# A change to a kernel

A Trainium2 kernel in Tile for eight cores. Each change is traced through the code before it is run; then its result is given, and at the end why.

## The inputs

From the reference program:

~~~python
kernel_name = 'mk_xattn_seq_d2_seqx_r2_c2e7a7'
~~~

The reference program's inputs, by name, type and shape, before any split over the cores:

~~~text
x: bfloat16 [16, 256, 2048]
ctx_4096: bfloat16 [16, 256, 2048]
mask_Bx1x4096_ff1: bfloat16 [16, 1, 2048]
L0_xattn_Wq: bfloat16 [256, 256]
L0_xattn_bq: bfloat16 [256]
L0_xattn_Wk: bfloat16 [256, 256]
L0_xattn_bk: bfloat16 [256]
L0_xattn_Wv: bfloat16 [256, 256]
L0_xattn_bv: bfloat16 [256]
L0_xattn_Wo: bfloat16 [256, 256]
L0_xattn_bo: bfloat16 [256]
L0_xattn_gn_w: bfloat16 [256]
L0_xattn_gn_b: bfloat16 [256]
L1_xattn_W_in: bfloat16 [768, 256]
L1_xattn_b_in: bfloat16 [768]
L1_xattn_W_out: bfloat16 [256, 256]
L1_xattn_b_out: bfloat16 [256]
~~~

## The kernel

This version passes the check below.

~~~python
import concourse.bass as bass
from concourse import mybir
from concourse.libnrt import PhysicalAddress, get_dma_mask_from_physical, logical_to_physical_core_id
from concourse.masks import make_identity
I32 = mybir.dt.int32
BF = mybir.dt.bfloat16
F32 = mybir.dt.float32
AF = mybir.ActivationFunctionType
ALU = mybir.AluOpType
AX = mybir.AxisListType
ET = mybir.EngineType
PSUM = bass.MemoryType.PSUM
CORES = ("core_a", "core_b", "hbm")
L = 2048
EPS = 1e-5
NEG = -1e30
LIMIT = 75.0
def input_shard_spec():
    return {"x": (CORES, None, None), "ctx_4096": (CORES, None, None),
            "mask_Bx1x4096_ff1": (CORES, None, None)}
def kernel(tc, ins, outs):
    nc = tc.nc
    out = outs[0]
    with (
        tc.tile_pool(name="const", bufs=1) as cp,
        tc.tile_pool(name="land_dram", bufs=1, space=bass.MemoryType.DRAM) as dp,
        tc.tile_pool(name="mm", bufs=3, space=PSUM) as pmm,
        tc.tile_pool(name="gr", bufs=1, space=PSUM) as pgr,
        tc.tile_pool(name="sc", bufs=1, space=PSUM) as psc,
        tc.tile_pool(name="av", bufs=1, space=PSUM) as pav,
    ):
        K = Kern(tc, nc, ins, out, cp, pmm, psc, pav)
        K.pgr = pgr
        with tc.tile_pool(name="land", bufs=1) as lp, tc.tile_pool(name="main", bufs=1) as mp:
            K.mp = mp
            K.loads()
            land = {}
            for r in range(1, 8):
                for k in range(4):
                    if r >= 6 and k < 2 or (r, k) == (5, 0):
                        land[r, k] = dp.tile([128, L], BF, name=f"land{r}_{k}")
                    else:
                        land[r, k] = lp.tile([128, L], BF, name=f"land{r}_{k}")
            with tc.collective(replica_groups=[list(range(8))], shared_outs=[t[:] for t in land.values()], sems=28) as cc:
                K.cc, K.land = cc, land
                with tc.manual_schedule(engines={ET.PE, ET.Activation, ET.DVE, ET.Pool}):
                    K.run()
class Kern:
    def __init__(self, tc, nc, ins, out, cp, pmm, psc, pav):
        self.tc, self.nc, self.ins, self.out = tc, nc, ins, out
        self.cp, self.pmm, self.psc, self.pav = cp, pmm, psc, pav
        self.nmm, self.gram_done = 0, False
    def mm(self, shape, dt=F32):
        self.nmm += 1
        if self.gram_done and self.nmm % 4 == 0:
            return self.pgr.tile(shape, dt, name="pg", tag="pg")
        return self.pmm.tile(shape, dt, name="mm", tag="mm")
    def t(self, shape, dt, tag, bufs=1):
        return self.mp.tile(shape, dt, name=tag, tag=tag, bufs=bufs)
    def loads(self):
        nc, cp, ins = self.nc, self.cp, self.ins
        ld = nc.sync.dma_start
        self.B, self.C, self.xo = [dict(), dict()], {}, []
        self.make_consts()
        for b in range(2):
            B = self.B[b]
            B["y"] = self.t([128, 2, L], BF, "y", 2)
            B["xo"] = [self.t([128, L], BF, f"xo{j}", 2) for j in range(2)]
            self.xo.append(B["xo"])
            B["acc"] = self.t([128, 48], F32, "acc", 2)
            B["st"] = self.t([128, 32], F32, "st", 2)
            B["bd"] = self.t([128, 4], F32, "bd", 2)
            B["yT"] = {}
        self.offs, tot = {}, 0
        order = ("L1_xattn_b_in", "L0_xattn_bq", "L0_xattn_bk", "L0_xattn_bv", "L0_xattn_bo", "L0_xattn_gn_w", "L1_xattn_b_out")
        for nm in order:
            self.offs[nm] = tot
            tot += ins[nm].shape[0]
        self.vec = cp.tile([1, tot], BF, name="vec")
        def ctx(b, n):
            sl = slice(512 * n, 512 * n + 512)
            ld(out=self.B[b]["y"][:, :, sl], in_=ins["ctx_4096"][b, :, sl].rearrange("(t p) l -> p t l", p=128))
        def weight(pool, nm, nb):
            w = pool.tile([128, nb, 256], BF, name="n" + nm, tag="n" + nm)
            ld(out=w[:], in_=ins[nm].rearrange("(t p) c -> p t c", p=128))
            return w
        def vecload(nm):
            n, o = ins[nm].shape[0], self.offs[nm]
            ld(out=self.vec[0:1, o:o + n], in_=ins[nm].rearrange("(o n) -> o n", o=1))
        win = self.win = self.t([128, 6, 256], BF, "win")
        ld(out=win[:], in_=ins["L1_xattn_W_in"].rearrange("(t p) c -> p t c", p=128))
        ctx(0, 0)
        vecload("L1_xattn_b_in")
        for n in range(1, 4):
            ctx(0, n)
        self.nat = {nm: weight(self.mp, nm, 2) for nm in ("L0_xattn_Wk", "L0_xattn_Wq")}
        vecload("L0_xattn_bq")
        vecload("L0_xattn_bk")
        for nm in ("L0_xattn_Wo", "L1_xattn_W_out"):
            self.nat[nm] = weight(self.mp, nm, 2)
        self.Wv0 = weight(cp, "L0_xattn_Wv", 2)
        for j in range(2):
            ld(out=self.xo[0][j][:], in_=ins["x"][0, 128 * j:128 * j + 128, :])
        for nm in ("L0_xattn_bv", "L0_xattn_bo", "L0_xattn_gn_w", "L1_xattn_b_out"):
            vecload(nm)
        self.mrows = self.t([32, 128], BF, "mrows")
        ld(out=self.mrows[:], in_=ins["mask_Bx1x4096_ff1"].rearrange("b o (t p) -> (b o t) p", p=128))
        for n in range(4):
            ctx(1, n)
        for j in range(2):
            ld(out=self.xo[1][j][:], in_=ins["x"][1, 128 * j:128 * j + 128, :])
    def make_consts(self):
        nc, cp = self.nc, self.cp
        self.zero = cp.tile([128, 512], BF, name="zero")
        nc.vector.memset(self.zero[:], 0.0)
        self.ident = cp.tile([128, 128], BF, name="ident")
        make_identity(nc, self.ident[:])
        self.one = cp.tile([1, 128], BF, name="one")
        nc.vector.memset(self.one[:], 1.0)
        self.ones32 = cp.tile([128, 128], F32, name="ones32")
        nc.vector.memset(self.ones32[:], 1.0)
        self.avg = cp.tile([128, 128], F32, name="avg")
        nc.vector.memset(self.avg[:], 1.0 / (256.0 * L))
        self.negm = cp.tile([128, 128], F32, name="negm")
        nc.vector.memset(self.negm[:], NEG)
        for j in range(4):
            nc.vector.memset(self.negm[32 * j:32 * j + 32, 32 * j:32 * j + 32], 0.0)
        self.mhalf = cp.tile([128, 2], F32, name="mhalf")
        nc.vector.memset(self.mhalf[:], -0.5)
        self.vt = [cp.tile([128, 4, 8, 33], BF, name=f"v{i}") for i in range(2)]
        for v in self.vt:
            nc.gpsimd.memset(v[:, :, :, 32:33], 1.0)
        self.yTt = [cp.tile([128, 4, 258], BF, name=f"yT{i}") for i in range(2)]
        for v in self.yTt:
            nc.gpsimd.memset(v[:, :, 256:257], 1.0)
        self.hm, self.onesb = cp.tile([128, 4], BF, name="hm"), cp.tile([128, 128], BF, name="onesb")
        nc.gpsimd.memset(self.hm[:], 0.0)
        for r in range(4):
            nc.gpsimd.memset(self.hm[32 * r:32 * r + 32, r:r + 1], 1.0)
        nc.gpsimd.memset(self.onesb[:], 1.0)
        nc.scalar.activation(self.mhalf[:, 0:1], self.ones32[:, 0:1], AF.Copy, scale=-0.5)
    def trw(self, dst, srcs):
        nc = self.nc
        ps = self.mm([128, 2, 512], BF)
        n = 0
        for src, blks in srcs:
            for bk in blks:
                for ct in range(2):
                    nc.tensor.transpose(ps[:, ct, 128 * n:128 * n + 128], src[:, bk, 128 * ct:128 * ct + 128], self.ident[:])
                n += 1
        nc.vector.tensor_copy(dst[:, 0, :], ps[:, 0, 0:128 * n])
        nc.scalar.copy(dst[:, 1, :], ps[:, 1, 0:128 * n])
    def setup_in(self):
        nc, cp = self.nc, self.cp
        self.WinT = cp.tile([128, 2, 768], BF, name="WinT")
        self.trw(self.WinT[:, :, 0:512], [(self.win, range(4))])
        self.trw(self.WinT[:, :, 512:768], [(self.win, range(4, 6))])
        self.cols = cp.tile([128, 10], F32, name="cols")
        ps = self.pav.tile([128, 2, 512], F32, name="av", tag="av")[:, 0, :]
        for j in range(2):
            nc.tensor.matmul(ps[:, j:j + 1], self.vec[0:1, 128 * j:128 * j + 128], self.one[0:1, 0:1], start=True, stop=True)
        nc.vector.tensor_copy(self.cols[:, 0:2], ps[:, 0:2])
    def setup_qk(self):
        cp = self.cp
        self.WqkT = cp.tile([128, 2, 512], BF, name="WqkT")
        self.trw(self.WqkT[:], [(self.nat["L0_xattn_Wq"], range(2)), (self.nat["L0_xattn_Wk"], range(2))])
        self.bkL = cp.tile([1, 256], F32, name="bkL")
        ak = self.offs["L0_xattn_bk"]
        self.nc.vector.tensor_scalar(self.bkL[:], self.vec[0:1, ak:ak + 256], float(L), None, op0=ALU.mult)
    def setup_o(self):
        nc, cp, vec, offs = self.nc, self.cp, self.vec, self.offs
        Wo = cp.tile([128, 2, 512], BF, name="WoT")
        self.trw(Wo[:], [(self.nat["L0_xattn_Wo"], range(2)), (self.nat["L1_xattn_W_out"], range(2))])
        self.WoT, self.WoutT = Wo[:, :, 0:256], Wo[:, :, 256:512]
        cols = [("L0_xattn_bv", 0), ("L0_xattn_bo", 0), ("L0_xattn_gn_w", 0), ("L1_xattn_b_in", 512)]
        ps = self.mm([128, 64])
        for i, (nm, o) in enumerate(cols):
            for j in range(2):
                a = offs[nm] + o + 128 * j
                nc.tensor.matmul(ps[:, 2 * i + j:2 * i + j + 1], vec[0:1, a:a + 128], self.one[0:1, 0:1], start=True, stop=True)
        nc.vector.tensor_copy(self.cols[:, 2:10], ps[:, 0:8])
        self.bv0c = cp.tile([128, 2], BF, name="bv0c")
        nc.vector.tensor_copy(self.bv0c[:], self.cols[:, 2:4])
    def setup_out(self):
        nc, cp = self.nc, self.cp
        pm = self.mm([128, 1024], BF)
        nc.tensor.transpose(pm[:, 0:32], self.mrows[:], self.ident[0:32, 0:32])
        self.maskc = cp.tile([128, 32], F32, name="maskc")
        nc.vector.tensor_copy(self.maskc[:], pm[:, 0:32])
        eq = self.t([128, 32], F32, "eq")
        nc.vector.tensor_scalar(eq[:], self.maskc[:], 1.0, None, op0=ALU.is_equal)
        self.mok = cp.tile([128, 2], F32, name="mok")
        nc.vector.tensor_reduce(self.mok[:], eq[:].rearrange("p (b t) -> p b t", b=2), axis=AX.X, op=ALU.min)
    def run(self):
        q = self
        wm = q.psc.tile([128, 2, 512], F32, name="sc", tag="sc")
        for _ in range(9):
            q.nc.tensor.matmul(wm[:, 0, :], q.zero[:, 0:128], q.zero[:], start=True, stop=True)
        q.pgt = q.pgr.tile([128, 512], F32, name="pg", tag="pg")
        q.setup_in()
        q.yt(0, 0)
        q.qk(0, 0)
        q.yt(0, 1)
        q.sqr(0, 0)
        q.qk(0, 1)
        q.sqr(0, 1)
        q.gr(0, 0)
        q.vproj(0)
        q.gr(0, 1)
        q.bd1(0)
        q.yt(0, 2)
        q.bd2(0)
        fill = [
            "gr 0 2,yt 0 3|setup_qk|gr 0 3,gevac 0|setup_o|ch1 0|",
            "ch2 0|yt 1 0|ch3 0|gr 1 0,yt 1 1|ch3b 0|gr 1 1",
            "ch4 0|yt 1 2|ch5 0|gr 1 2|o 0 0|o 0 1",
            "o 0 2|yt 1 3|o 0 3|gr 1 3,gevac 1|stats 0|ch1 1",
            "setup_out|z 0 0|ch2 1|z 0 1|guard 0|ch3 1,z 0 2",
            "z 0 3,ch3b 1|guard_b 0|flag 0,finish 0|scale 0,ch4 1||ch5 1",
            "o 1 0|o 1 1|o 1 2|o 1 3||",
            "stats 1|guard 1|znq 1 0|znq 1 1,zsq 1 0 0||zsq 1 0 1,zsq 1 1 0",
        ]
        def do(tasks):
            for t in tasks.split(","):
                if t:
                    nm, *a = t.split()
                    getattr(q, nm)(*[int(v) for v in a])
        for s in range(8):
            f = fill[s].split("|")
            if s < 7:
                q.qk(s + 1, 0)
            if 0 < s < 7:
                q.bd2(s)
            do(f[0])
            if s == 7:
                q.bd2(s)
            if s < 7:
                q.sqr(s + 1, 0)
            q.scav(s, 0)
            do(f[1])
            if s < 7:
                q.qk(s + 1, 1)
            do(f[2])
            if s < 7:
                q.sqr(s + 1, 1)
            q.scav(s, 1)
            do(f[3])
            if s < 7:
                q.vproj(s + 1)
            do(f[4])
            if s > 0:
                q.tr(s - 1)
            do(f[5])
            if s < 7:
                q.bd1(s + 1)
        q.scav(8, 0)
        q.scav(8, 1)
        q.znq(1, 2)
        q.tr(7, (0,))
        q.tr(7, (1,))
        q.zsq(1, 1, 1)
        q.zsq(1, 2)
        q.guard_b(1)
        q.zmm(1, 3)
        q.flag(1)
        q.zst(1, 3)
        q.zsq(1, 3)
        q.finish(1)
        q.scale(1)
    def yt(self, b, g):
        nc, PE, B = self.nc, self.nc.tensor, self.B[b]
        B["yT"][g] = yT = self.yTt[g % 2]
        ps = self.mm([128, 4, 256], BF)
        for i in range(4):
            lt = 4 * g + i
            for ct in range(2):
                PE.transpose(ps[:, i, 128 * ct:128 * ct + 128], B["y"][:, ct, 128 * lt:128 * lt + 128], self.ident[:])
        (nc.vector.tensor_copy if g % 2 else nc.scalar.copy)(yT[:, :, 0:256], ps[:])
    def gr(self, b, g):
        PE, B = self.nc.tensor, self.B[b]
        if g == 0:
            B["pg"] = self.pgt
            PE.matmul(B["pg"][:], self.zero[:, 0:128], self.zero[:], start=True, stop=False, skip_group_check=True)
        pg, yT = B["pg"], B["yT"][g]
        for i in range(4):
            last = g == 3 and i == 3
            PE.matmul(pg[:, 0:257], yT[:, i, 0:128], yT[:, i, 0:257], start=False, stop=last, skip_group_check=True)
            PE.matmul(pg[:, 257:386], yT[:, i, 128:256], yT[:, i, 128:257], start=False, stop=last, skip_group_check=True)
    def gevac(self, b):
        V, B = self.nc.vector, self.B[b]
        pg = B["pg"]
        B["G"] = G = self.t([128, 2, 256], BF, "G")
        B["sc"] = sc = self.t([128, 2], BF, "sc")
        if b == 1:
            self.nmm, self.gram_done = 0, True
        V.tensor_copy(G[:, 0, :], pg[:, 0:256])
        self.nc.scalar.copy(G[:, 1, 128:256], pg[:, 257:385])
        V.tensor_copy(sc[:, 0:1], pg[:, 256:257])
        V.tensor_copy(sc[:, 1:2], pg[:, 385:386])
    def ch1(self, b):
        PE, V, B = self.nc.tensor, self.nc.vector, self.B[b]
        G, sc = B["G"], B["sc"]
        pt = self.mm([128, 1024], BF)
        PE.transpose(pt[:, 0:128], G[:, 0, 128:256], self.ident[:])
        V.tensor_copy(G[:, 1, 0:128], pt[:, 0:128])
        pr = self.mm([1, 512])
        for k in range(2):
            PE.matmul(pr[:], sc[:, k:k + 1], self.WqkT[:, k, :], start=(k == 0), stop=(k == 1))
        B["rows"] = rows = self.t([1, 512], BF, "rows")
        self.nc.scalar.copy(rows[:, 0:256], pr[:, 0:256])
        V.tensor_tensor(rows[:, 256:512], pr[:, 256:512], self.bkL[:], op=ALU.add)
    def ch2(self, b):
        PE, B = self.nc.tensor, self.B[b]
        ph = self.mm([128, 2, 256])
        for m in range(2):
            for k in range(2):
                PE.matmul(ph[:, m, :], B["G"][:, k, 128 * m:128 * m + 128], self.WqkT[:, k, 256:512], start=(k == 0), stop=(k == 1))
        B["H"] = H = self.t([128, 2, 256], BF, "H")
        self.nc.scalar.copy(H[:], ph[:])
    def ch3(self, b):
        PE, V, S, B = self.nc.tensor, self.nc.vector, self.nc.scalar, self.B[b]
        H, rows, st = B["H"], B["rows"], B["st"]
        p0 = self.mm([128, 2, 128])
        aq, ak = self.offs["L0_xattn_bq"], self.offs["L0_xattn_bk"]
        for j in range(2):
            sl = slice(128 * j, 128 * j + 128)
            for k in range(2):
                PE.matmul(p0[:, j, :], self.WqkT[:, k, sl], H[:, k, sl], start=(k == 0), stop=False)
            PE.matmul(p0[:, j, :], self.vec[0:1, aq + 128 * j:aq + 128 * j + 128], rows[:, 256 + 128 * j:384 + 128 * j], start=False, stop=False)
            PE.matmul(p0[:, j, :], rows[:, sl], self.vec[0:1, ak + 128 * j:ak + 128 * j + 128], start=False, stop=True)
        s0 = self.t([128, 2, 128], F32, "s0")
        V.scalar_tensor_tensor(s0[:], in0=p0[:], scalar=1.0 / 16.0, in1=self.negm[:].unsqueeze(1).broadcast_to([128, 2, 128]), op0=ALU.mult, op1=ALU.add)
        V.tensor_reduce(st[:, 0:2], s0[:], axis=AX.X, op=ALU.max, negate=True)
        B["A0"] = A0 = self.t([128, 2, 128], BF, "A0")
        for j in range(2):
            S.activation(A0[:, j, :], s0[:, j, :], AF.Exp, bias=st[:, j:j + 1], accum_out=st[:, 2 + j:3 + j])
    def ch3b(self, b):
        V, B = self.nc.vector, self.B[b]
        A0, st = B["A0"], B["st"]
        V.reciprocal(st[:, 4:6], st[:, 2:4])
        V.tensor_tensor(A0[:], A0[:], st[:, 4:6].unsqueeze(2).broadcast_to([128, 2, 128]), op=ALU.mult)
    def ch4(self, b):
        PE, B = self.nc.tensor, self.B[b]
        A0 = B["A0"]
        p1 = self.mm([128, 2, 256])
        for j in range(2):
            PE.matmul(p1[:, j, :], A0[:, j, :], self.WoT[:, j, :], start=True, stop=True)
        B["T1"] = T1 = self.t([128, 2, 256], BF, "T1")
        self.nc.scalar.copy(T1[:], p1[:])
    def ch5(self, b):
        PE, V, B = self.nc.tensor, self.nc.vector, self.B[b]
        T1, st = B["T1"], B["st"]
        p2 = self.mm([128, 2, 256])
        for j in range(2):
            for k in range(2):
                PE.matmul(p2[:, j, :], self.Wv0[:, k, 128 * j:128 * j + 128], T1[:, k, :], start=(k == 0), stop=(k == 1))
        B["MT"] = MT = self.t([128, 2, 256], BF, "MT", 2)
        self.nc.scalar.copy(MT[:], p2[:])
        p3 = self.mm([128, 2])
        for j in range(2):
            for k in range(2):
                PE.matmul(p3[:, j:j + 1], T1[:, k, 128 * j:128 * j + 128], self.bv0c[:, k:k + 1], start=(k == 0), stop=(k == 1))
        V.tensor_tensor(st[:, 6:8], p3[:], self.cols[:, 4:6], op=ALU.add)
    def qk(self, s, j):
        b, n = divmod(s, 4)
        PE, V, S, B = self.nc.tensor, self.nc.vector, self.nc.scalar, self.B[b]
        sl = slice(512 * n, 512 * n + 512)
        if j == 0:
            self.C[s] = dict(q=self.t([128, 2, 512], BF, "q", 2), k=self.t([128, 2, 512], BF, "k", 2))
        C = self.C[s]
        for w, nm in ((0, "q"), (256, "k")):
            ps = self.mm([128, 512])
            for k in range(2):
                PE.matmul(ps[:], self.WinT[:, k, w + 128 * j:w + 128 * j + 128], B["y"][:, k, sl], start=(k == 0), stop=(k == 1))
            if w == 0:
                V.tensor_scalar(C[nm][:, j, :], ps[:], self.cols[:, j:j + 1], None, op0=ALU.add)
            else:
                S.copy(C[nm][:, j, :], ps[:])
    def sqr(self, s, j):
        G, C = self.nc.gpsimd, self.C[s]
        m = self.t([128, 2, 512], BF, "sq", 2)
        for a, nm in enumerate("qk"):
            v = C[nm][:, j, :]
            (self.nc.vector if s == 0 else G).tensor_tensor(m[:, a], v, v, op=ALU.mult)
        if j == 0:
            (self.nc.vector if s == 0 else G).tensor_tensor(m[:, :, 0:256], m[:, :, 0:256], m[:, :, 256:512], op=ALU.add)
        C.setdefault("sq", []).append(m)
    def bd1(self, s):
        V, PE, C = self.nc.vector, self.nc.tensor, self.C[s]
        st = C["st"] = self.gram_done
        ps = (self.mm([128, 52]) if self.gram_done else self.pgt[:, 400 + 56 * (s % 2):452 + 56 * (s % 2)])
        C["bp"] = ps[:, 48:49]
        ps = ps[:, 0:48].rearrange("p (n r) -> p n r", r=4)
        n = 0
        for j in range(2):
            for a in range(2):
                for h in range(4 if j else 2):
                    PE.matmul(ps[:, n, :], C["sq"][j][:, a, 128 * h:128 * h + 128], self.hm[:], start=st, stop=True, skip_group_check=not st)
                    n += 1
        f = self.t([128, 1], F32, "bdm", 2)
        V.tensor_reduce(f[:], ps[:, 0:n].rearrange("p n r -> p (n r)"), axis=AX.X, op=ALU.max)
        C["fb"] = fb = self.t([128, 1], BF, "bdf", 2)
        V.tensor_scalar(fb[:], f[:], LIMIT * 32.0 ** 0.5, None, op0=ALU.is_le)
    def bd2(self, s):
        C, n = self.C[s], s % 4
        ps = C["bp"]
        self.nc.tensor.matmul(ps, self.onesb[:], C["fb"][:], start=C["st"], stop=True, skip_group_check=not C["st"])
        self.nc.vector.tensor_scalar(self.B[s // 4]["bd"][:, n:n + 1], ps, 127.5, 32.0 ** -0.5, op0=ALU.is_ge, op1=ALU.mult)
    def vproj(self, s):
        b, n = divmod(s, 4)
        PE, V, B, C = self.nc.tensor, self.nc.vector, self.B[b], self.C[s]
        C["v"] = v = self.vt[s % 2]
        for i in range(2):
            ps = self.mm([128, 2, 8, 32])
            for u in range(2):
                lt = 4 * n + 2 * i + u
                for k in range(2):
                    PE.matmul(ps[:, u], B["y"][:, k, 128 * lt:128 * lt + 128], self.WinT[:, k, 512:768], start=(k == 0), stop=(k == 1))
            (V.tensor_copy if i else self.nc.scalar.copy)(v[:, 2 * i:2 * i + 2, :, 0:32], ps[:])
    def scav(self, s, g):
        nc, PE, V, S = self.nc, self.nc.tensor, self.nc.vector, self.nc.scalar
        av = s > 0
        if av:
            Cp = self.C[s - 1]
            if s == 8 and g == 1:
                pa = self.psc.tile([128, 2, 512], F32, name="sc", tag="sc")
            else:
                pa = self.pav.tile([128, 2, 512], F32, name="av", tag="av")
            def phase(ph):
                for h in range(8):
                    et, gg, r = h // 4, (h % 4) // 2, h % 2
                    for c in range(2):
                        u = c ^ ph
                        i = 2 * g + u
                        PE.matmul(pa[64 * c:64 * c + 64, u, 33 * h:33 * h + 33], Cp["P"][gg][64 * c:64 * c + 64, r, et, i, :],
                                  Cp["v"][64 * c:64 * c + 64, i, h, :], start=True, stop=True)
            phase(0)
        if s < 8:
            C = self.C[s]
            ps = self.psc.tile([128, 2, 2, 4, 64], F32, name="sc", tag="sc")
            for et in range(2):
                for i in range(4):
                    for c in range(2):
                        t0 = 128 * i + 64 * c
                        for r in range(2):
                            h = 2 * g + r
                            PE.matmul(ps[64 * c:64 * c + 64, r, et, i, :], C["k"][32 * h:32 * h + 32, et, t0:t0 + 64],
                                      C["q"][32 * h:32 * h + 32, et, t0:t0 + 64], start=True, stop=True)
            p = self.t([128, 2, 2, 4, 64], BF, "P", 4)
            S.activation(p[:], ps[:], AF.Exp, scale=self.B[s // 4]["bd"][:, s % 4:s % 4 + 1])
            C.setdefault("P", []).append(p)
        if av:
            phase(1)
            b, n = divmod(s - 1, 4)
            pav = pa[:, :, 0:264].rearrange("p u (h d) -> p u h d", h=8)
            if "an" not in Cp:
                Cp["an"] = self.t([128, 4, 8, 32], BF, "an", 2)
            rc = self.t([128, 2, 8], F32, "rc", 2)
            V.reciprocal(rc[:], pav[:, :, :, 32])
            V.tensor_tensor(Cp["an"][:, 2 * g:2 * g + 2], pav[:, :, :, 0:32], rc[:].unsqueeze(3).broadcast_to([128, 2, 8, 32]), op=ALU.mult)
    def tr(self, s, halves=None):
        PE, C = self.nc.tensor, self.C[s]
        if "aT" not in C:
            C["aT"] = self.t([128, 2, 512], BF, "attnT", 4)
        aT = C["aT"]
        tiles = range(4) if halves is None else range(2 * halves[0], 2 * halves[0] + 2)
        ps = self.mm([128, 2, 512], BF)
        for i in tiles:
            for et in range(2):
                PE.transpose(ps[:, et, 128 * i:128 * i + 128], C["an"][:, i, 4 * et:4 * et + 4, :].rearrange("p h d -> p (h d)"), self.ident[:])
        cs = slice(128 * tiles[0], 128 * tiles[-1] + 128)
        self.nc.scalar.copy(aT[:, :, cs], ps[:, :, cs])
    def o(self, b, n):
        PE, V, S, B = self.nc.tensor, self.nc.vector, self.nc.scalar, self.B[b]
        xo, acc, MT = B["xo"], B["acc"], B["MT"]
        sl = slice(512 * n, 512 * n + 512)
        pp = []
        for j in range(2):
            ps = self.mm([128, 512])
            for k in range(2):
                PE.matmul(ps[:], MT[:, k, 128 * j:128 * j + 128], xo[k][:, sl], start=(k == 0), stop=(k == 1))
            pp.append(ps)
        for j in range(2):
            V.scalar_tensor_tensor(xo[j][:, sl], in0=pp[j][:], scalar=B["st"][:, 6 + j:7 + j], in1=xo[j][:, sl], op0=ALU.add, op1=ALU.add,
                                   accum_out=acc[:, 4 * j + n:4 * j + n + 1])
            junk = self.t([128, 512], BF, "junk", 2)
            S.activation(junk[:], xo[j][:, sl], AF.Square, accum_out=acc[:, 8 + 4 * j + n:9 + 4 * j + n])
    def stats(self, b):
        nc, V, B = self.nc, self.nc.vector, self.B[b]
        pst = self.mm([128, 16])
        nc.tensor.matmul(pst[:], self.avg[:], B["acc"][:, 0:16], start=True, stop=True)
        B["g"] = g = self.t([128, 16], F32, "g", 2)
        V.tensor_reduce(g[:, 0:2], pst[:].rearrange("p (s m) -> p s m", s=2), axis=AX.X, op=ALU.add)
        V.scalar_tensor_tensor(g[:, 2:3], in0=g[:, 0:1], scalar=-1.0, in1=g[:, 0:1], op0=ALU.mult, op1=ALU.mult)
        V.scalar_tensor_tensor(g[:, 3:4], in0=g[:, 1:2], scalar=EPS, in1=g[:, 2:3], op0=ALU.add, op1=ALU.add)
        nc.gpsimd.tensor_tensor(g[:, 4:5], g[:, 3:4], self.mhalf[:, 0:1], op=ALU.pow)
        nc.gpsimd.tensor_scalar(g[:, 6:8], self.cols[:, 6:8], g[:, 4:5], None, op0=ALU.mult)
    def z(self, b, n, sq=True):
        self.zmm(b, n)
        self.zst(b, n)
        if sq:
            self.zsq(b, n)
    def znq(self, b, n):
        self.z(b, n, False)
    def zmm(self, b, n):
        PE, aT = self.nc.tensor, self.C[4 * b + n]["aT"]
        self.zp = []
        for j in range(2):
            ps = self.mm([128, 512])
            for et in range(2):
                PE.matmul(ps[:], self.WoutT[:, et, 128 * j:128 * j + 128], aT[:, et, :], start=(et == 0), stop=(et == 1))
            self.zp.append(ps)
    def zst(self, b, n):
        V, B = self.nc.vector, self.B[b]
        xo, acc, g = B["xo"], B["acc"], B["g"]
        sl = slice(512 * n, 512 * n + 512)
        for j in range(2):
            V.scalar_tensor_tensor(xo[j][:, sl], in0=xo[j][:, sl], scalar=g[:, 6 + j:7 + j], in1=self.zp[j][:], op0=ALU.mult, op1=ALU.add,
                                   accum_out=acc[:, 24 + 4 * j + n:25 + 4 * j + n])
    def zsq(self, b, n, *js):
        S, B = self.nc.scalar, self.B[b]
        xo, acc = B["xo"], B["acc"]
        sl = slice(512 * n, 512 * n + 512)
        for j in js or range(2):
            junk = self.t([128, 512], BF, "junk", 2)
            S.activation(junk[:], xo[j][:, sl], AF.Square, scale=L ** -0.5, accum_out=acc[:, 32 + 4 * j + n:33 + 4 * j + n])
    def guard(self, b):
        V, B = self.nc.vector, self.B[b]
        w = self.t([128, 2], F32, "gw", 2)
        V.tensor_reduce(w[:, 0:1], B["bd"][:], axis=AX.X, op=ALU.min)
        V.scalar_tensor_tensor(w[:, 1:2], in0=w[:, 0:1], scalar=0.0, in1=self.mok[:, b:b + 1], op0=ALU.is_gt, op1=ALU.mult)
        B["gw"] = w
    def guard_b(self, b):
        ps = self.mm([1, 1])
        self.nc.tensor.matmul(ps[:], self.ones32[:, 0:1], self.B[b]["gw"][:, 1:2], start=True, stop=True)
        f = self.t([1, 1], I32, "flag", 2)
        self.nc.vector.tensor_copy(f[:], ps[:])
        self.B[b]["flag"] = f
    def flag(self, b):
        self.B[b]["good"] = self.nc.values_load(self.B[b]["flag"][0:1, 0:1], engines=[ET.PE, ET.Activation, ET.DVE, ET.SP, ET.Pool],
                                                min_val=0, max_val=128)
    def finish(self, b):
        tc, good = self.tc, self.B[b]["good"]
        with tc.If(good < 128, preferred_fallthrough_block=False):
            self.fallback(b)
        self.znorm(b)
    def fallback(self, b):
        nc, tc, PE, V, S, B = self.nc, self.tc, self.nc.tensor, self.nc.vector, self.nc.scalar, self.B[b]
        xo, acc, g, MT, t = B["xo"], B["acc"], B["g"], B["MT"], self.t
        for j in range(2):
            nc.sync.dma_start(out=xo[j][:], in_=self.ins["x"][b, 128 * j:128 * j + 128, :])
        bm, bh = t([128, 4], BF, "fbm"), t([128, 2], BF, "fbh")
        V.memset(bm[:], 0.0)
        V.memset(bh[:], 0.0)
        for r in range(4):
            V.memset(bm[32 * r:32 * r + 32, r:r + 1], 1.0)
            V.memset(bh[32 * r:32 * r + 32, r // 2:r // 2 + 1], 1.0)
        bv1b = t([128, 2, 128], BF, "fbv")
        for j in range(2):
            V.tensor_scalar(bv1b[:, j, :], self.ones32[:], self.cols[:, 8 + j:9 + j], None, op0=ALU.mult)
        pc = self.mm([128, 256])
        for j in range(2):
            PE.matmul(pc[:], bv1b[:, j, :], self.WoutT[:, j, :], start=(j == 0), stop=False)
        a = self.offs["L1_xattn_b_out"]
        PE.matmul(pc[:], self.one[0:1, 0:128], self.vec[0:1, a:a + 256], start=False, stop=True)
        c2 = t([1, 256], BF, "fc2")
        V.tensor_copy(c2[:], pc[0:1, :])
        with tc.For_i(0, 16, 1) as it:
            col = bass.ds(it * 128, 128)
            y, x = t([128, 2, 128], BF, "fy"), t([128, 2, 128], BF, "fx")
            V.tensor_copy(y[:], B["y"][:, :, col])
            for j in range(2):
                V.tensor_copy(x[:, j, :], xo[j][:, col])
            mrow, mcol = t([1, 128], BF, "fmr"), t([128, 1], F32, "fmc")
            nc.sync.dma_start(out=mrow[:], in_=self.ins["mask_Bx1x4096_ff1"][b, :, col])
            V.tensor_copy(mcol[:], self.maskc[:, bass.ds(it + 16 * b, 1)])
            neg, m1 = t([1, 128], BF, "fneg"), t([1, 128], BF, "fm1")
            V.tensor_scalar(neg[:], mrow[:], 0.0, -1e9 * 32.0 ** 0.5, op0=ALU.is_le, op1=ALU.mult)
            V.tensor_scalar(m1[:], mrow[:], -1.0, None, op0=ALU.add)
            q = t([128, 2, 128], BF, "fq")
            big = t([128, 6, 256], BF, "win")
            kz = big[:, 0:4, :].rearrange("p a b -> p (a b)").rearrange("p (e h l) -> p e h l", e=2, h=4)
            p = big[:, 4:6, :].rearrange("p a b -> p (a b)").rearrange("p (h l) -> p h l", h=8)
            for j in range(2):
                for w in (0, 256):
                    ps = self.mm([128, 128])
                    for kk in range(2):
                        PE.matmul(ps[:], self.WinT[:, kk, w + 128 * j:w + 128 * j + 128], y[:, kk, :], start=(kk == 0), stop=(kk == 1))
                    if w == 0:
                        V.tensor_scalar(q[:, j, :], ps[:], self.cols[:, j:j + 1], None, op0=ALU.add)
                    else:
                        V.tensor_tensor(kz[:, j], ps[:].unsqueeze(1).broadcast_to([128, 4, 128]),
                                        bm[:].unsqueeze(2).broadcast_to([128, 4, 128]), op=ALU.mult)
            ps = self.mm([128, 8, 64])
            for c in range(2):
                cs = slice(64 * c, 64 * c + 64)
                PE.matmul(ps[cs], self.one[0:1, 0:64], neg[0:1, cs].unsqueeze(1).broadcast_to([1, 8, 64]),
                          start=True, stop=False, skip_group_check=True)
                for et in range(2):
                    PE.matmul(ps[cs, 4 * et:4 * et + 4, :], q[:, et, cs], kz[:, et, :, cs], start=False, stop=(et == 1), skip_group_check=True)
            mx, sm = t([128, 8], F32, "fmx"), t([128, 8], F32, "fsm")
            V.tensor_reduce(mx[:], ps[:], axis=AX.X, op=ALU.max)
            e = t([128, 8, 64], F32, "fe")
            V.tensor_tensor(e[:], ps[:], mx[:].unsqueeze(2).broadcast_to([128, 8, 64]), op=ALU.subtract)
            S.activation(e[:], e[:], AF.Exp, scale=32.0 ** -0.5)
            V.tensor_reduce(sm[:], e[:], axis=AX.X, op=ALU.add)
            V.reciprocal(sm[:], sm[:])
            V.tensor_scalar(sm[:], sm[:], mcol[:], None, op0=ALU.mult)
            V.tensor_tensor(p, e[:], sm[:].unsqueeze(2).broadcast_to([128, 8, 64]), op=ALU.mult)
            vd = t([128, 2, 256], BF, "nL0_xattn_Wk").rearrange("p c (a h d) -> p c a h d", a=4, h=2)
            y2 = t([128, 2, 256], BF, "nL0_xattn_Wq").rearrange("p k (c h l) -> p k c h l", c=2, h=2)
            V.tensor_copy(y2, y[:].rearrange("p k (c l) -> p k c l", c=2).unsqueeze(3).broadcast_to([128, 2, 2, 2, 64]))
            for c in range(2):
                pv = self.mm([128, 256])
                for kk in range(2):
                    PE.matmul(pv[:], y2[:, kk, c].rearrange("p h l -> p (h l)"), self.WinT[:, kk, 512:768], start=(kk == 0), stop=(kk == 1))
                V.tensor_tensor(vd[:, c], pv[:].rearrange("p (a h d) -> p a h d", a=4, h=2),
                                bh[:].unsqueeze(1).unsqueeze(3).broadcast_to([128, 4, 2, 32]), op=ALU.mult)
            pt = self.mm([128, 4, 128], BF)
            for a in range(4):
                PE.transpose(pt[:, a, :], p[:, 2 * a:2 * a + 2, :].rearrange("p h k -> p (h k)"), self.ident[:])
            pT = t([128, 2, 256], BF, "nL0_xattn_Wo").rearrange("p e (a l) -> p (e a) l", a=2)
            V.tensor_copy(pT, pt[:])
            an = t([128, 256], BF, "fan")
            for c in range(2):
                cs = slice(64 * c, 64 * c + 64)
                pa = self.mm([128, 4, 64])
                for a in range(4):
                    PE.matmul(pa[cs, a, :], pT[:, a, cs], vd[:, c, a].rearrange("p h d -> p (h d)"), start=True, stop=True)
                V.tensor_copy(an[cs, :], pa[cs].rearrange("p a d -> p (a d)"))
            pt = self.mm([128, 2, 128], BF)
            for et in range(2):
                PE.transpose(pt[:, et, :], an[:, 128 * et:128 * et + 128], self.ident[:])
            aT = t([128, 2, 128], BF, "faT")
            V.tensor_copy(aT[:], pt[:])
            o = t([128, 2, 128], BF, "fo")
            for j in range(2):
                js = slice(128 * j, 128 * j + 128)
                po = self.mm([128, 128])
                for kk in range(2):
                    PE.matmul(po[:], MT[:, kk, js], x[:, kk, :], start=(kk == 0), stop=(kk == 1))
                V.scalar_tensor_tensor(o[:, j, :], in0=po[:], scalar=B["st"][:, 6 + j:7 + j], in1=x[:, j, :], op0=ALU.add, op1=ALU.add)
                pz = self.mm([128, 128])
                for et in range(2):
                    PE.matmul(pz[:], self.WoutT[:, et, js], aT[:, et, :], start=(et == 0), stop=False)
                PE.matmul(pz[:], c2[0:1, js], m1[0:1, :], start=False, stop=True)
                V.scalar_tensor_tensor(xo[j][:, col], in0=o[:, j, :], scalar=g[:, 6 + j:7 + j], in1=pz[:], op0=ALU.mult, op1=ALU.add)
        V.memset(acc[:, 24:40], 0.0)
        for j in range(2):
            V.tensor_reduce(acc[:, 24 + 4 * j:25 + 4 * j], xo[j][:], axis=AX.X, op=ALU.add)
            S.activation(B["y"][:, j, :], xo[j][:], AF.Square, scale=L ** -0.5, accum_out=acc[:, 32 + 4 * j:33 + 4 * j])
    def znorm(self, b):
        nc, V, B = self.nc, self.nc.vector, self.B[b]
        a = B["acc"]
        B["w"] = w = self.t([128, 16], F32, "w", 2)
        V.tensor_reduce(w[:, 0:4], a[:, 24:40].rearrange("p (j n) -> p j n", j=4), axis=AX.X, op=ALU.add)
        V.scalar_tensor_tensor(w[:, 4:6], in0=w[:, 0:2], scalar=-1.0 / (L * L), in1=w[:, 0:2], op0=ALU.mult, op1=ALU.mult)
        V.scalar_tensor_tensor(w[:, 6:8], in0=w[:, 4:6], scalar=EPS, in1=w[:, 2:4], op0=ALU.add, op1=ALU.add)
        nc.gpsimd.tensor_tensor(w[:, 8:10], w[:, 6:8], self.mhalf[:], op=ALU.pow)
        V.tensor_scalar(w[:, 10:12], w[:, 0:2], 1.0 / L, None, op0=ALU.mult)
    def scale(self, b):
        V, xo, w = self.nc.vector, self.B[b]["xo"], self.B[b]["w"]
        for j in range(2):
            for sl in (slice(0, L // 2), slice(L // 2, L)) if j == 0 else (slice(0, L),):
                V.tensor_scalar(xo[j][:, sl], xo[j][:, sl], w[:, 10 + j:11 + j], w[:, 8 + j:9 + j], op0=ALU.subtract, op1=ALU.mult)
        self.exchange(b)
    def exchange(self, b):
        nc, tc, cc, land, out = self.nc, self.tc, self.cc, self.land, self.out
        xo = self.xo[b]
        for arm in tc.SwitchCoreId([ET.Pool, ET.SP], n=256):
            me = arm.logical % 8
            base = arm.logical - me
            ph = [logical_to_physical_core_id(base + r, arm.node_id_4, trn_type="TRN2") for r in range(8)]
            if me == 0:
                cc.wait_entry_barrier(synchronizes=[land[1, 0][:]])
                for j in range(2):
                    k = 2 * b + j
                    rows = slice(128 * j, 128 * j + 128)
                    for sl in (slice(0, L // 2), slice(L // 2, L)) if j == 0 else (slice(0, L),):
                        nc.sync.dma_start(out=out[b, rows, sl], in_=xo[j][:, sl])
                    for r in range(1, 8):
                        cc.wait_inc(cc.sems[4 * (r - 1) + k], bin(get_dma_mask_from_physical(ph[r], ph[0])).count("1"), acquire=[land[r, k][:]])
                for j in range(2):
                    k = 2 * b + j
                    rows = slice(128 * j, 128 * j + 128)
                    for r in range(1, 8):
                        nc.sync.dma_start(out=out[2 * r + b, rows, :], in_=land[r, k][:])
            else:
                pa = PhysicalAddress.from_phys(ph[0], node_id=arm.node_id_4)
                mask = get_dma_mask_from_physical(arm.pa.phys, ph[0])
                for j in range(2):
                    k = 2 * b + j
                    cc.remote_dma(land[me, k][:], xo[j][:], remote_sem=cc.sems[4 * (me - 1) + k], pid=pa.pnc, routing_id=pa.rid, dma_engine_mask=mask)
~~~

## The check

Each version is built for the chip and then run in the instruction-level simulator with its race detector on. The run must end, and the outputs must be finite and agree with the reference within bounds. A version can fail by a data race, a semaphore race, a deadlock, NaN or inf, wrong values, a read of memory that it has not written, or a refusal by the build. The simulator fills memory that was never written with NaN and refuses most reads of bytes that still belong to an earlier tile. Tile gives a tile its slot at its first write; tiles of one tag take their slots in the order in which the code first writes them, while other ready work may be reordered; a deadlock over slots is found when the kernel is built.

## Change 1, to the kernel above

~~~diff
--- before.py
+++ after.py
@@ -215,9 +215,9 @@
             "ch2 0|yt 1 0|ch3 0|gr 1 0,yt 1 1|ch3b 0|gr 1 1",
             "ch4 0|yt 1 2|ch5 0|gr 1 2|o 0 0|o 0 1",
             "o 0 2|yt 1 3|o 0 3|gr 1 3,gevac 1|stats 0|ch1 1",
-            "setup_out|z 0 0|ch2 1|z 0 1|guard 0|ch3 1,z 0 2",
-            "z 0 3,ch3b 1|guard_b 0|flag 0,finish 0|scale 0,ch4 1||ch5 1",
-            "o 1 0|o 1 1|o 1 2|o 1 3||",
+            "setup_out,guard 0|z 0 0|ch2 1,guard_b 0|z 0 1||ch3 1,z 0 2,flag 0",
+            "z 0 3,ch3b 1||finish 0|scale 0,ch4 1||",
+            "ch5 1|o 1 0|o 1 1|o 1 2|o 1 3|",
             "stats 1|guard 1|znq 1 0|znq 1 1,zsq 1 0 0||zsq 1 0 1,zsq 1 1 0",
         ]
         def do(tasks):
~~~

### Trace

1. The diff, in order.
- Row 4 of `fill`: `guard 0` moves from part 4 to part 0 behind `setup_out` (tag `gw`, reads of `bd` and `mok`). `guard_b 0` arrives in part 2 behind `ch2 1` (one PSUM tile, tag `flag`). `flag 0` arrives at the end of part 5 (registers on five engines).
- Row 5: parts 1, 4 and 5 become empty. `finish 0` stays in part 2 and `scale 0,ch4 1` in part 3.
- Row 6: `ch5 1` opens part 0. `o 1 0` to `o 1 3` shift to parts 1 to 4.

2. Parsing. Does `f[5]` exist in every row? Row 4 splits into `setup_out,guard 0`, `z 0 0`, `ch2 1,guard_b 0`, `z 0 1`, an empty string, and `ch3 1,z 0 2,flag 0`, which is six. Row 5 has six with parts 1, 4 and 5 empty, and row 6 has six with the last empty. `if t:` skips empty strings.

3. Does `guard 0` read written bytes? It reduces `B["bd"][:]`, four columns of batch 0. `bd2(s)` writes column `s % 4`: column 0 by `bd2(0)` before the loop, columns 1, 2 and 3 by `bd2` early in trips 1, 2 and 3. At trip 4, `bd2(4)` writes batch 1's tile. The other operand, `self.mok[:, 0:1]`, comes from `tensor_reduce` in `setup_out`, the task directly ahead. All writers precede the guard, so the read holds.

4. `guard_b 0` multiplies `ones32` by `gw[:, 1:2]`, written in part 0, and copies the [1,1] result to an int32 `flag` tile. The matmul is a closed single group with `start=True, stop=True`. `flag 0` loads the tile in part 5, after that copy.

5. Can the value go stale between `flag 0` in trip 4 and `finish 0` in trip 5? `B["good"]` is per batch. `flag` and `gw` have two buffers, and `guard 1` does not run until trip 7. Nothing printed between the two opens a branch or a loop. The tail already has `flag(1)`, `zst`, `zsq`, `finish(1)`, so a loaded value held over other instructions is legal here. The flag depends on no later instruction, so an engine that stalls on the load is released by PE and DVE work already queued.

6. PSUM rotation. `mm` has three slots, and every fourth call after `gevac 1` takes `pg`. Which tile lives across other allocations? `bd1(s+1)` stores `C["bp"] = ps[:, 48:49]`, written again by `bd2(s+1)`. Between them, for `bd1(5)`: part 5 of trip 4 precedes `bd1(5)`, then `qk(6, 0)` makes two calls, then `bd2(5)`. Call k is `bd1`, k+1 and k+2 are `qk`; an `mm` slot returns no sooner than k+3, and `pg` at k+4. For `bd1(6)`: `qk(7, 0)`, then `bd2(6)`, and only then `ch5 1`, because `bd2` stands ahead of `do(f[0])` when `0 < s < 7`. For `bd1(7)`: one call in `stats 1`, then `bd2(7)`. No slot cycle forms.

7. Do other pairs overrun the slots? `z` takes two tiles consumed by `zst` at once, `o` takes two consumed in the same call, and `ch5` evacuates `p2` to `MT` before taking `p3`. The calls made ahead of `finish 0` are the same in number: `guard_b` precedes it in both versions and `ch5 1` follows it in both. The fallback's choice of `pg` calls is therefore unchanged, and no `bp` is live at the `If`, since `bd2(5)` is already issued.

8. `ch5 1` in trip 6 reads `T1` from `ch4 1` in trip 5 part 3; `T1` has no later writer. It writes `MT` (batch 1's slot of two) and `st[:, 6:8]`. `o 1 0` reads both in part 1, after it. `o 1 3` in part 4 writes `acc` columns 3, 7, 11 and 15, and `stats 1` reads columns 0 to 15 in trip 7. `znq 1 0` follows `stats 1`. The order stays complete.

9. Does `finish 0` still follow all of batch 0's `z`? `tr(3)` runs in trip 4, `z 0 2` in part 5, `z 0 3` in trip 5 part 0. `znorm` then reads `acc[:, 24:40]`, all sixteen columns written. `scale 0` follows.

10. Engines and memory: no instruction is new, only the place of existing ones, and PSUM is read by DVE and ScalarE alone, as the Trainium skill's PSUM page demands. The riskiest change is the early `flag 0`, closed by the `flag` copy in trip 4 part 2 and by the per-batch value. The forecast is a pass.

Verdict before the run: it passes the check (chance of passing: 91 in 100).

### Result

The version passed the check.

## Why change 1 passed

A near version deadlocked:

~~~text
concourse.bass_interp.DeadlockException: Deadlock detected!
Tile pg_3558 (needed by I-3559, InstMatmult from kernel.py::377) is waiting for a slot of tag 'pg' (without tag= or offset=, a tile's tag is its name) of pool 'gr' (bufs=1); all of that tag's slots are held by pg_3522.
If the tiles on a line above must be live at the same time, raise bufs= for their tag or give some of them another tag.
Core 0, ins I-3560, InstMatmult from kernel.py::377 deadlocked waiting for instruction I-3559, InstMatmult from kernel.py::377 to start in instruction I-3560
[cut]
~~~

From that version to this one:

~~~diff
--- before.py
+++ after.py
@@ -217,6 +217,6 @@
             "o 0 2|yt 1 3|o 0 3|gr 1 3,gevac 1|stats 0|ch1 1",
             "setup_out,guard 0|z 0 0|ch2 1,guard_b 0|z 0 1||ch3 1,z 0 2,flag 0",
-            "z 0 3,ch3b 1||finish 0|scale 0,ch4 1||ch5 1",
-            "o 1 0|o 1 1|o 1 2|o 1 3||",
+            "z 0 3,ch3b 1||finish 0|scale 0,ch4 1||",
+            "ch5 1|o 1 0|o 1 1|o 1 2|o 1 3|",
             "stats 1|guard 1|znq 1 0|znq 1 1,zsq 1 0 0||zsq 1 0 1,zsq 1 1 0",
         ]
@@ -251,10 +251,7 @@
             if s > 0:
                 q.tr(s - 1)
-            if s != 5:
-                do(f[5])
+            do(f[5])
             if s < 7:
                 q.bd1(s + 1)
-            if s == 5:
-                do(f[5])
         q.scav(8, 0)
         q.scav(8, 1)
~~~

The easiest place to break is the `bd1(6)` tile. `C["bp"] = ps[:, 48:49]` keeps it live until `bd2(6)` writes and reads that column. `mm()` sends every fourth call after `gevac 1` to tag `pg`, which has one slot. Counted from that reset, with the fallback's 16 calls, `bd1(6)` is call 52, so it holds `pg`.

Here `qk(7, 0)` takes calls 53 and 54, then `q.bd2(s)` frees the tile. Only afterwards does `ch5 1`, at the head of row 6, take 55 and 56, the latter `pg`.

In the near version `ch5 1` stood in row 5's last part, and `if s == 5:` ran it after `bd1(6)`. Its `p2` and `p3` took 53 and 54, so `qk(7, 0)` took 55 and 56. Call 56 asked for `pg` while `bd2(6)` was still behind it in the order. That fits the message: `pg_3558` waits and `pg_3522` holds the slot; likely these are the second `qk(7, 0)` tile and the `bd1(6)` tile.

The deciding rule comes from the code and the message: a slot is not handed on while its tile has a later use, and with `bufs=1`, in an order fixed by `manual_schedule`, the next `pg` request on PE must follow any such use on PE, here `bd2`'s matmul. The deadlock gives no program for a chip.

The trace in hindsight. The forecast was right. Step 6 decided it: it put `bd2(6)` ahead of `ch5 1` and saw that only the two `qk(7, 0)` calls lie between `bd1(6)` and `bd2(6)`. The recount agrees: 52 for `bd1(6)`, 53 and 54 for `qk`, next `pg` at 56.

Step 10 is false in "The riskiest change is the early `flag 0`": the near version has that same early `flag 0` and its message is about `pg`; the place of `ch5 1` is the riskiest. Step 1 has a slip: part 4 of row 5 was already empty, so only parts 1 and 5 become empty. The other steps hold, step 7's equal call count before `finish 0` included.

The pass settles step 5's doubt, in the simulator, about holding the loaded value from trip 4 to trip 5. No step rested on left-out lines.

To carry over. When tasks that take PSUM tiles are moved in a hand-ordered schedule, count the allocations between a tile's first write and its last use, here `bd1` to `bd2`, against the slots of its tag, including any counter that picks the tag.
